# A change to a kernel

A Trainium2 kernel in raw Bass. Each change is traced through the code before it is run; then its result is given, and at the end why.

## The inputs

From the reference program:

~~~python
kernel_name = 'mk_pixart_seq_d2_seqx_r8_73e909'
~~~

The reference program's inputs, by name, type and shape:

~~~text
x: float32 [2, 512, 128]
ctx_1024: float32 [2, 77, 128]
cond_1024: float32 [2, 128]
L0_xcond_ln1_g: float32 [128]
L0_xcond_ln1_b: float32 [128]
L0_xcond_aff1_w: float32 [128, 256]
L0_xcond_aff1_b: float32 [256]
L0_xcond_ln2_g: float32 [128]
L0_xcond_ln2_b: float32 [128]
L0_xcond_aff2_w: float32 [128, 256]
L0_xcond_aff2_b: float32 [256]
L0_xcond_sa_qw: float32 [128, 128]
L0_xcond_sa_qb: float32 [128]
L0_xcond_sa_kw: float32 [128, 128]
L0_xcond_sa_kb: float32 [128]
L0_xcond_sa_vw: float32 [128, 128]
L0_xcond_sa_vb: float32 [128]
L0_xcond_sa_ow: float32 [128, 128]
L0_xcond_sa_ob: float32 [128]
L0_xcond_ca_qw: float32 [128, 128]
L0_xcond_ca_qb: float32 [128]
L0_xcond_ca_kw: float32 [128, 128]
L0_xcond_ca_kb: float32 [128]
L0_xcond_ca_vw: float32 [128, 128]
L0_xcond_ca_vb: float32 [128]
L0_xcond_ca_ow: float32 [128, 128]
L0_xcond_ca_ob: float32 [128]
L0_xcond_ffn_w1: float32 [128, 512]
L0_xcond_ffn_b1: float32 [512]
L0_xcond_ffn_w2: float32 [512, 128]
L0_xcond_ffn_b2: float32 [128]
L1_xcond_ln_gamma: float32 [128]
L1_xcond_ln_beta: float32 [128]
L1_xcond_Wq: float32 [128, 128]
L1_xcond_Wk: float32 [128, 128]
L1_xcond_Wv: float32 [128, 128]
L1_xcond_router_W: float32 [384, 3]
L1_xcond_router_b: float32 [3]
L1_xcond_e_w1: float32 [3, 384, 256]
L1_xcond_e_b1: float32 [3, 256]
L1_xcond_e_w2: float32 [3, 256, 128]
L1_xcond_e_b2: float32 [3, 128]
L1_xcond_gate_w1: float32 [384, 128]
L1_xcond_gate_b1: float32 [128]
L1_xcond_gate_w2: float32 [128, 128]
L1_xcond_gate_b2: float32 [128]
L1_xcond_out_w: float32 [128, 128]
L1_xcond_out_b: float32 [128]
~~~

## The kernel

This version passes the check below. Parts that the changes do not touch are left out, as marked.

~~~python
from contextlib import ExitStack
import concourse.bass as bass
from concourse import mybir
F32 = mybir.dt.float32
BF16 = mybir.dt.bfloat16
ALU = mybir.AluOpType
ACT = mybir.ActivationFunctionType
AX = mybir.AxisListType
B, L, D = 2, 512, 128
H, DH = 16, 8
LC = 77
DFF = 512
P = 128
QT = L // P
E, RH = 3, 256
RC = RH // P
NE = E * RC + 1
NF = DFF // P
EPS = 1e-5
SCALE = 1.0 / (DH ** 0.5)
SCALE1 = D ** -0.5
HEADS = 4
GROUPS = H // HEADS
PARTS = 3
Q_RUNS = [(0, 3), (1, 2), (2, 1)]
K_RUNS = [(None, 3), (None, 2), (None, 1)]
STACK_DMAS = 16 * 3
STRIP_DMAS = 16 * 2
STACK = 6 * DH
STRIP = 64
VECTORS = [("ln1_g", 1), ("ln1_b", 1), ("aff1_b", 2), ("ln2_g", 1), ("ln2_b", 1), ("aff2_b", 2),
           ("sa_qb", 1), ("sa_kb", 1), ("sa_vb", 1), ("sa_ob", 1), ("ca_qb", 1), ("ca_kb", 1),
           ("ca_vb", 1), ("ca_ob", 1), ("ffn_b1", DFF // P), ("ffn_b2", 1), ("ln_gamma", 1),
           ("ln_beta", 1), ("e_b1", E * RC), ("gate_b1", 1), ("gate_b2", 1), ("out_b", 1),
           ("cond", B)]
EARLY = [("vec", sum(n for _, n in VECTORS)), ("aff1_w", 2 * D), ("sa_qw", D), ("sa_kw", D),
         ("sa_vw", D)]
LATE = [("ctxT", B * LC), ("ca_kw", D), ("ca_vw", D), ("Wk", D), ("WqT", D), ("Wv", D),
        ("sa_ow", D), ("ca_qw", D), ("ca_ow", D), ("aff2_w", 2 * D), ("ffn_w1", DFF),
        ("ffn_w2", DFF), ("router_W", 3 * E), ("e_w1", 3 * E * RH), ("e_w2", E * RC * D),
        ("gate_w1", 3 * D), ("gate_w2", D), ("out_w", D)]
def places(fields):
    at, out = 0, {}
    for name, n in fields:
        out[name] = at
        at += n
    return out, at
VEC_AT, _ = places(VECTORS)
EARLY_AT, EARLY_N = places(EARLY)
LATE_AT, LATE_N = places(LATE)
SELF, CROSS = 0, 1
TWO_ONES = 1 + 0x3F80 / 2 ** 23
EVENTS = (4 * QT, 4)
WARM = 8
ROUND = ("M", 0, 1, "M", "V", "M", 2, "M", 3)
WITH_V = ROUND.index("V")
RING = GROUPS
HIDDEN_RING = (3, 6)
def plan():
    steps = []
    units = [(kind, b, g) for kind in (SELF, CROSS) for b in range(B) for g in range(GROUPS)]
    rounds = [(u, kt) for u in units for kt in range(QT if u[0] == SELF else 1)]
    todo = [(u, e) for u in units for e in range(EVENTS[u[0]])]
    due = {}
    reach = 2 * GROUPS
    def maxima(last_unit):
        if todo and units.index(todo[0][0]) < last_unit:
            u, e = todo.pop(0)
            steps.append(("maxima", u, e))
            if e == EVENTS[u[0]] - 1:
                steps.append(("split",) + u)
    def put(n, place, step):
        due.setdefault((n, place), []).append(step)
    def flush(warms):
        for where in sorted(due):
            for step in due[where]:
                if step[0] in ("natural", "turn", "project"):
                    steps.append(("open", warms))
                if step[0] != "reach":
                    steps.append(step)
        due.clear()
        steps.append(("open", warms))
    for _ in range(EVENTS[SELF]):
        maxima(1)
    steps.append(("mrows",) + units[0])
    for _ in range(WARM):
# ... lines 87 to 90 left out
        at = units.index(unit)
# ... lines 92 to 164 left out
    return steps
def hidden(b, first, end):
    return [(half, b, c) for c in range(first, end) for half in ("hidden_x", "hidden_ev")]
def counts(steps):
    seen, out = {}, []
    for s in steps:
        k = s[0]
        out.append(seen.get(k, 0))
        seen[k] = out[-1] + 1
    return out
def block_program(nc, x_nat, x_T, early, late, router_b, e_b2, out_T):
    steps = plan()
    nth = counts(steps)
    TURNS = {"mrows": "mT_out", "natural": "o_out", "turn": "oT_out", "project": "x_out",
             "queries": "rest_qx"}
    bank_reader, before = [], None
# ... lines 181 to 191 left out
    ROUNDS = sum(s[0] == "scores" for s in steps) // HEADS
# ... lines 193 to 196 left out
    with ExitStack() as ctx:
        def sb(name, shape, dt=F32):
            return ctx.enter_context(nc.sbuf_tensor(name, shape, dt))
        def psum(name, shape, dt=F32):
            return ctx.enter_context(nc.psum_tensor(name, shape, dt))
        def sem(name):
            return ctx.enter_context(nc.semaphore(name))
# ... lines 204 to 210 left out
        ident16 = sb("ident16", [P, P], BF16)
# ... lines 212 to 218 left out
        lnA = sb("lnA", [P, 2, B])
        lnB = sb("lnB", [P, 2, B])
        normed = sb("normed", [P, B * QT, D])
        xnT = sb("xnT", [P, B, L])
        QS = sb("QS", [P, B, H // 2, L], BF16)
        KS = sb("KS", [P, B, H // 2, L], BF16)
        QX = sb("QX", [P, B, H // 2, L], BF16)
        KX = sb("KX", [P, H // 2, B * LC], BF16)
        part = sb("part", [P, 2, PARTS, L], BF16)
        rest = sb("rest", [P, 2, L])
        partx = sb("partx", [P, PARTS, B * LC], BF16)
        restx = sb("restx", [P, B * LC])
        VS = sb("VS", [P, B * QT, H, 32])
        VX = sb("VX", [LC, B, H, 32])
        PT = sb("PT", [P, 2, HEADS, L])
# ... lines 234 to 237 left out
        U = sb("U", [P, 2, L])
        rden = sb("rden", [P, 2, QT, 8])
        O = sb("O", [P, QT, D])
        OT = sb("OT", [P, L])
# ... lines 242 to 263 left out
        S = psum("S", [P, 3, 512])
        ST = psum("ST", [P, 3, 512])
        UP = psum("UP", [P, 512])
        MB = psum("MB", [P, 512])
        MB16 = MB[:, :].bitcast(BF16)
        def bank(b, i):
            n = 4 * b + i
            if n < 4:
                return ST[:, n, :] if n < 3 else S[:, 2, :]
            return [S[:, 0, :], S[:, 1, :], UP[:, :], MB[:, :]][n - 4]
        def mlp_bank(b, c):
            return S[:, c % 2, :] if b == 0 else bank(b, c)
        def mlp_out_bank(b):
            return S[:, 0, :] if b == 0 else bank(b, 3)
        def norm_bank(site, b, i):
            return S[:, i, :] if (site, b) == (1, 0) else bank(b, i)
        def hidden_bank(b, c):
            if b == 0:
                return bank(0, c % HIDDEN_RING[0])
            return [bank(1, 0), bank(1, 1), bank(0, 2), bank(0, 3), bank(0, 0), bank(0, 1)][c % HIDDEN_RING[1]]
        scr_q = nc.dram_tensor("scr_q", [2 * B, 6, P, L], BF16, kind="Internal").ap()
        scr_k = nc.dram_tensor("scr_k", [B, 6, P, L], BF16, kind="Internal").ap()
        scr_kx = nc.dram_tensor("scr_kx", [6, P, B * LC], BF16, kind="Internal").ap()
        def ve(name, i=0, n=1):
            at = EARLY_AT["vec"] + VEC_AT[name] + i
            return w_early[:, at:at + n]
        def we(name, i=0, n=D):
            at = EARLY_AT[name] + i * D
            return w_early[:, at:at + n]
        def wl(name, i=0, n=D):
            at = LATE_AT[name] + i * D
            return w_late[:, at:at + n]
        names = """ld_x ld_early ld_xT ld_late ld_small consts ones_set zeros_set
            aff_ready aff_out stats_out rstd_in rstd_out bn_out normed_out normT_ready xnT_out0 xnT_out1
            q_ready k_ready v_ready q1_out k1_out v_out q2_out k2_out rest_q rest_k q3_out k3_out
            stack_q0 stack_q1 stack_k0 stack_k1 stack_qx0 stack_qx1 stack_kx strips_0 strips_1 strips_qx0 strips_qx1
            ctx_ready ctx_v_ready kx1_out kx_rest kx2_out kx3_out strips_kx vx_out kT1_out v1_out
            mod_step kfold_out small_ready small_out
            s_ready max_out negm_out mp1 mp2 mparts mrows_ready mT_out mrows_in0 mrows_in1
            st_ready exp_out u_ready u_out nat_ready rden_out o_out turn_ready oT_out
            proj_ready x_out qx_ready qx1_out rest_qx qx2_out qx3_out
            n_ready n_stats n_aggr n_var n_rstd n_normed nT_ready nT_out0 nT_out1
            f_ready f_out f2_ready x3_out l_s_ready l_max l_sub l_exp l_sum l_rec l_p l_pT l_pT_out
            l_ev l_ev_out r_ready r_lg r_mx r_sub r_exp r_sum r_rec r_p r_pT r_pT_out
            e_ready e_out pb_ready e_scaled e2_ready rt_out g2_ready g_out d_ready d_out y_out
            stored""".split()
        s = {n: sem(n) for n in names}
        block = ctx.enter_context(nc.Block())
        @block.sync
        def _(sp):
            sp.dma_start(xn[:, :, :], x_nat).then_inc(s["ld_x"], 16)
            sp.dma_start(w_early[:, :], early).then_inc(s["ld_early"], 16)
            sp.dma_start(w_late[:, :], late).then_inc(s["ld_late"], 16)
            sp.dma_start(xT[:, :, :], x_T).then_inc(s["ld_xT"], 16)
            sp.dma_start(rb_row[:, :], router_b).then_inc(s["ld_small"], 16)
            sp.dma_start(b2_rows[:, :], e_b2).then_inc(s["ld_small"], 16)
            def stack(scr, dense, runs, done):
                at = 0
                for first, times in runs:
                    if first is None:
                        src = dense[:, 0:times, :]
                    else:
                        src = dense[:, first:first + 1, :].to_broadcast([P, times, dense.shape[2]])
                    sp.dma_start(scr[at:at + times].rearrange("i p t -> p i t"), src).then_inc(done, 16)
                    at += times
            def strips(dst, scr, done):
                for q in range(2):
                    sp.dma_start(dst[STRIP * q:STRIP * q + STACK].rearrange("p k t -> p (k t)"),
                                 scr[:, 64 * q:64 * q + 64, :].rearrange("i (d k) t -> i d (k t)", d=DH)
                                 ).then_inc(done, 16)
            for b in range(B):
                sp.wait_ge(s["q3_out"], b + 1)
                stack(scr_q[b], part[:, 0, :, :], Q_RUNS, s[f"stack_q{b}"])
                sp.wait_ge(s["k3_out"], b + 1)
                stack(scr_k[b], part[:, 1, :, :], K_RUNS, s[f"stack_k{b}"])
                if b == 0:
                    sp.wait_ge(s["ones_set"], 2)
                sp.wait_ge(s[f"stack_q{b}"], STACK_DMAS)
                strips(QS[:, b, :, :], scr_q[b], s[f"strips_{b}"])
                sp.wait_ge(s[f"stack_k{b}"], STACK_DMAS)
                strips(KS[:, b, :, :], scr_k[b], s[f"strips_{b}"])
                if b == 0:
                    sp.wait_ge(s["kx3_out"], 1)
                    stack(scr_kx, partx[:, :, :], K_RUNS, s["stack_kx"])
            sp.wait_ge(s["stack_kx"], STACK_DMAS)
            strips(KX[:, :, :], scr_kx, s["strips_kx"])
            for i, step in enumerate(steps):
                if step[0] == "mrows":
                    kind, b, g = step[1:]
                    n = nth[i]
                    sp.wait_ge(s["mT_out"], n + 1)
                    dst = QS if kind == SELF else QX
                    for q in range(2):
                        row = STRIP * q + STACK
                        sp.dma_start(dst[row:row + PARTS, b, 2 * g:2 * g + 2, :],
                                     mT[2 * PARTS * q:2 * PARTS * (q + 1), n % 2, :]
                                     ).then_inc(s[f"mrows_in{n % 2}"], 16)
                elif step[0] == "queries":
                    b = step[1]
                    sp.wait_ge(s["qx3_out"], b + 1)
                    stack(scr_q[B + b], part[:, 0, :, :], Q_RUNS, s[f"stack_qx{b}"])
                    sp.wait_ge(s[f"stack_qx{b}"], STACK_DMAS)
                    strips(QX[:, b, :, :], scr_q[B + b], s[f"strips_qx{b}"])
            for b in range(B):
                sp.wait_ge(s["y_out"], b + 1)
                sp.dma_start(out_T[b], dT[:, b, :]).then_inc(s["stored"], 16)
            sp.wait_ge(s["stored"], 16 * B)
        @block.gpsimd
        def _(pool):
            g = nc.gpsimd
            g.memset(ident[:, :], 0.0).then_inc(s["zeros_set"], 1)
            g.memset(ident16[:, :], 0.0).then_inc(s["zeros_set"], 1)
            g.memset(pick[:, :, :], 0.0).then_inc(s["zeros_set"], 1)
            g.memset(half[:, :], -0.5).then_inc(s["zeros_set"], 1)
            g.memset(ones_row[:, :], 1.0).then_inc(s["consts"], 1)
            pool.wait_ge(s["zeros_set"], 4)
            for t in (ident, ident16):
                g.affine_select(out=t[:, :], in_=t[:, :], compare_op=ALU.not_equal, fill=1.0, base=0,
                                pattern=[[-1, P]], channel_multiplier=1).then_inc(s["consts"], 1)
            g.affine_select(out=pick[:, :, :], in_=pick[:, :, :], compare_op=ALU.not_equal, fill=1.0,
                            base=0, pattern=[[-1, E], [0, P]], channel_multiplier=1).then_inc(s["consts"], 1)
            for t in (KS[:, :, :, :], KX[:, :, :]):
                g.memset(t.bitcast(F32), TWO_ONES).then_inc(s["ones_set"], 1)
            pool.wait_ge(s["rstd_in"], 1)
            g.tensor_tensor(rstd[:, :], rstd[:, :], half[:, :], ALU.pow).then_inc(s["rstd_out"], 1)
# ... lines 389 to 400 left out
                    pool.wait_ge(s["max_out"], event_at[(k, b, grp), EVENTS[k] - 1] + 1)
                    if n >= RING:
                        pool.wait_ge(s["mrows_ready"], n - RING + 1)
                    g.tensor_copy(mpart[:, sl, :, :, 0, :], negm[:, sl, :, :, :]).then_inc(s["mp1"], 1)
                    pool.wait_ge(s["mp1"], 2 * n + 1)
                    g.tensor_tensor(mrest[:, sl, :, :, :], negm[:, sl, :, :, :], mpart[:, sl, :, :, 0, :], ALU.subtract).then_inc(s["mp1"], 1)
                    pool.wait_ge(s["mp1"], 2 * n + 2)
                    g.tensor_copy(mpart[:, sl, :, :, 1, :], mrest[:, sl, :, :, :]).then_inc(s["mp2"], 1)
                    pool.wait_ge(s["mp2"], n + 1)
                    g.tensor_tensor(mpart[:, sl, :, :, 2, :], mrest[:, sl, :, :, :], mpart[:, sl, :, :, 1, :], ALU.subtract).then_inc(s["mparts"], 1)
                elif step[0] == "norm":
                    b = step[2]
                    pool.wait_ge(s["n_var"], nth[i] + 1)
                    g.tensor_tensor(rstd[:, b * QT:(b + 1) * QT], rstd[:, b * QT:(b + 1) * QT],
                                    half[:, b * QT:(b + 1) * QT], ALU.pow).then_inc(s["n_rstd"], 1)
        @block.tensor
        def _(pe):
            mm = nc.tensor.matmul
            pe.wait_ge(s["consts"], 4)
            pe.wait_ge(s["ld_early"], 16)
            cond = ve("cond", 0, B)
            for i in range(2):
                last = mm(MB[:, B * i:B * i + B], we("aff1_w", i), cond, start=True, stop=True)
            last.then_inc(s["aff_ready"], 1)
            for b in range(B):
                for t in range(QT):
                    pe.wait_ge(s["normed_out"], b * QT + t + 1)
                    last = nc.tensor.transpose(ST[:, b, t * P:(t + 1) * P], normed[:, b * QT + t, :], ident[:, :])
                last.then_inc(s["normT_ready"], 1)
            for b in range(B):
                pe.wait_ge(s[f"xnT_out{b}"], 1)
                mm(ST[:, 2 * b, :] if b else S[:, 0, :], we("sa_qw"), xnT[:, b, :], start=True, stop=True).then_inc(s["q_ready"], 1)
                mm(S[:, 1 + b, :], we("sa_kw"), xnT[:, b, :], start=True, stop=True).then_inc(s["k_ready"], 1)
                if b:
                    pe.wait_ge(s["v_out"], 2)
                for t in range(QT):
                    last = mm(UP[:, t * P:(t + 1) * P], xnT[:, b, t * P:(t + 1) * P], we("sa_vw"), start=True, stop=True)
                last.then_inc(s["v_ready"], 1)
            pe.wait_ge(s["ld_late"], 16)
            ctxT = wl("ctxT", 0, B * LC)
            pe.wait_ge(s["aff_out"], 1)
            mm(MB[:, 0:B * LC], wl("ca_kw"), ctxT, start=True, stop=True)
            mm(MB[:, B * LC:2 * B * LC], wl("Wk"), ctxT, start=True, stop=True).then_inc(s["ctx_ready"], 1)
            for b in range(B):
                c = ctxT[:, b * LC:(b + 1) * LC]
                mm(ST[0:LC, 0, b * D:(b + 1) * D], c, wl("ca_vw"), start=True, stop=True)
                last = mm(ST[0:LC, 0, (B + b) * D:(B + b + 1) * D], c, wl("Wv"), start=True, stop=True)
            last.then_inc(s["ctx_v_ready"], 1)
            pe.wait_ge(s["kT1_out"], 1)
            mm(ST[:, 1, 0:B * LC], wl("WqT"), kT1[:, :], start=True, stop=True)
            at = B * LC
            for i in range(2):
                mm(ST[:, 1, at + B * i:at + B * i + B], wl("aff2_w", i), cond, start=True, stop=True)
            at += 2 * B
            mm(ST[:, 1, at:at + 1], wl("sa_ow"), ve("sa_vb"), start=True, stop=True)
            mm(ST[:, 1, at + 1:at + 2], wl("ca_ow"), ve("ca_vb"), start=True, stop=True)
            at += 2
            for c in range(E * RC + 1):
                w = e_w1(wl, c, 2)
                mm(ST[:, 1, at + B * c:at + B * c + B], w, cond, start=True, stop=True)
            at += B * (E * RC + 1)
            pe.wait_ge(s["ld_small"], 32)
            for b in range(B):
                o = ST[:, 1, at + E * b:at + E * b + E]
                mm(o, cond[:, b:b + 1].to_broadcast([P, P]), router_w(w_late, 2), start=True, stop=False)
                last = mm(o, ones_row[:, :], rb_row[:, :], start=False, stop=True)
            last.then_inc(s["small_ready"], 1)
# ... lines 468 to 497 left out
            def scores(unit, kt, n, j):
# ... lines 499 to 510 left out
                if kind == SELF:
                    mm(ST[:, k % 3, :], KS[r, b, block, kt * P:(kt + 1) * P], QS[r, b, block, :],
                       start=True, stop=True).then_inc(s["st_ready"], 1)
                else:
                    mm(ST[0:LC, k % 3, :], KX[r, block, b * LC:(b + 1) * LC], QX[r, b, block, :],
                       start=True, stop=True).then_inc(s["st_ready"], 1)
            def values(unit, kt, n):
                kind, b, g = unit
                nk = QT if kind == SELF else 1
                first = g % 2 == 0 and kt == 0
                final = g % 2 == 1 and kt == nk - 1
                w = (kind * B + b) * 2 + g // 2
# ... lines 523 to 539 left out
            for i, step in enumerate(steps):
# ... lines 541 to 605 left out
                elif kind == "ffn1":
# ... lines 607 to 611 left out
                    elif b == 0 and c >= 2:
                        pe.wait_ge(s["f_out"], c - 1)
                    mm(mlp_bank(b, c), wl("ffn_w1", c), xnT[:, b, :], start=True, stop=True).then_inc(s["f_ready"], 1)
                elif kind == "ffn2":
                    b, c = step[1:]
# ... lines 617 to 620 left out
                elif kind == "context":
# ... lines 622 to 625 left out
                    for t in range(QT):
                        last = mm(bank(b, 2)[:, t * LC:(t + 1) * LC], xnT[:, b, t * P:(t + 1) * P],
                                  kfold[:, b * LC:(b + 1) * LC], start=True, stop=True)
                    last.then_inc(s["l_s_ready"], 1)
# ... lines 630 to 639 left out
                elif kind == "router":
                    b = step[1]
                    pe.wait_ge(s["l_ev_out"], b + 1)
                    for t in range(QT):
                        o = bank(b, 3)[:, t * E:(t + 1) * E]
                        mm(o, xnT[:, b, t * P:(t + 1) * P], router_w(w_late, 0), start=True, stop=False)
                        last = mm(o, evT[:, b, t * P:(t + 1) * P], router_w(w_late, 1), start=False, stop=True)
                    last.then_inc(s["r_ready"], 1)
                elif kind == "hidden_x":
# ... lines 649 to 655 left out
                    elif b == 1 and c == 5:
                        pe.wait_ge(s["d_out"], 1)
                    mm(hidden_bank(b, c), e_w1(wl, c, 0), xnT[:, b, :], start=True, stop=False)
                elif kind == "hidden_ev":
                    b, c = step[1:]
# ... lines 661 to 669 left out
                    b = step[1]
                    pe.wait_ge(s["e_out"], (b + 1) * NE)
                    pe.wait_ge(s["r_pT_out"], b + 1)
                    for e in range(E):
                        mm(bank(b, e), pick[:, e, :], prT[:, b, :], start=True, stop=True).then_inc(s["pb_ready"], 1)
                    mm(bank(b, 3), b2_rows[:, :], prT[:, b, :], start=True, stop=False)
                elif kind == "combine":
                    b, c = step[1:]
                    pe.wait_ge(s["e_scaled"], b * E * RC + c + 1)
                    last = mm(bank(b, 3), wl("e_w2", c), eh[:, b, c, :], start=False, stop=(c == E * RC - 1))
                    if c == E * RC - 1:
                        last.then_inc(s["e2_ready"], 1)
                elif kind == "out":
                    b = step[1]
                    mm(bank(b, 0), wl("gate_w2"), eh[:, b, E * RC, :], start=True, stop=True).then_inc(s["g2_ready"], 1)
                    pe.wait_ge(s["rt_out"], b + 1)
                    mm(bank(b, 1), wl("out_w"), rtT[:, b, :], start=True, stop=True).then_inc(s["d_ready"], 1)
        @block.scalar
        def _(act):
            a = nc.scalar.activation
            def first_part(ps, bias, dense, out_sem):
                a(dense, ps, ACT.Identity, bias=bias).then_inc(out_sem, 1)
            act.wait_ge(s["ld_early"], 16)
            act.wait_ge(s["aff_out"], 1)
            act.wait_ge(s["normT_ready"], 2)
            a(xnT[:, 1, :], ST[:, 1, :], ACT.Identity, bias=lnB[:, 0, 1:2], scale=lnA[:, 0, 1:2]).then_inc(s["xnT_out1"], 1)
            def values_out(b):
                act.wait_ge(s["v_ready"], b + 1)
                act.wait_ge(s["ones_set"], 8)
                dst = VS[:, b * QT:(b + 1) * QT, :, :].rearrange("p a (r s j) c -> p (a r) s j c", s=2, j=HEADS)
                src = UP[:, :].rearrange("p (ar s j d) -> p ar s j d", s=2, j=HEADS, d=DH)
                for sl in range(2):
                    nc.scalar.copy(dst[:, :, sl, :, 16 * sl:16 * sl + DH], src[:, :, sl, :, :]).then_inc(s["v_out"], 1)
            act.wait_ge(s["q_ready"], 1)
            first_part(S[:, 0, :], ve("sa_qb"), part[:, 0, 0, :], s["q1_out"])
            act.wait_ge(s["k_ready"], 1)
            first_part(S[:, 1, :], ve("sa_kb"), part[:, 1, 0, :], s["k1_out"])
            values_out(0)
            values_out(1)
            act.wait_ge(s["ctx_ready"], 1)
            nc.scalar.copy(kT1[:, :], MB[:, B * LC:2 * B * LC]).then_inc(s["kT1_out"], 1)
            first_part(MB[:, 0:B * LC], ve("ca_kb"), partx[:, 0, :], s["kx1_out"])
            act.wait_ge(s["ctx_v_ready"], 1)
            dst = VX[:, :, :, :].rearrange("p a (r s j) c -> p (a r) s j c", s=2, j=HEADS)
            src = ST[0:LC, 0, 0:B * D].rearrange("p (ar s j d) -> p ar s j d", s=2, j=HEADS, d=DH)
            for sl in range(2):
                nc.scalar.copy(dst[:, :, sl, :, 16 * sl:16 * sl + DH], src[:, :, sl, :, :]).then_inc(s["vx_out"], 1)
            nc.scalar.copy(v1[:, :, :], ST[0:LC, 0, B * D:2 * B * D].rearrange("p (b d) -> p b d", b=B)).then_inc(s["v1_out"], 1)
            act.wait_ge(s["stack_q0"], STACK_DMAS)
            first_part(ST[:, 2, :], ve("sa_qb"), part[:, 0, 0, :], s["q1_out"])
            act.wait_ge(s["stack_k0"], STACK_DMAS)
            first_part(S[:, 2, :], ve("sa_kb"), part[:, 1, 0, :], s["k1_out"])
            for i, step in enumerate(steps):
                kind = step[0]
                if kind == "exps":
                    unit, kt, n, j = step[1:]
                    rows = P if unit[0] == SELF else LC
                    if n >= 2 and j == 0:
                        act.wait_ge(s["u_ready"], n - 1)
                    k = HEADS * n + j
                    act.wait_ge(s["st_ready"], k + 1)
                    a(PT[0:rows, n % 2, j, :], ST[0:rows, k % 3, :], ACT.Exp, scale=SCALE).then_inc(s["exp_out"], 1)
                elif kind == "mrows":
                    n = nth[i]
                    act.wait_ge(s["mrows_ready"], n + 1)
                    if n >= 2:
                        act.wait_ge(s[f"mrows_in{n % 2}"], 32 * (n // 2))
                    nc.scalar.copy(mT[:, n % 2, :], MB16[0:PARTS * HEADS, 0:L]).then_inc(s["mT_out"], 1)
                elif kind == "gather":
                    n = nth[i]
                    unit_n = last_round(steps, step)
                    act.wait_ge(s["u_ready"], unit_n + 1)
                    if n >= 2:
                        act.wait_ge(s["nat_ready"], n - 1)
                    nc.scalar.copy(U[:, n % 2, :], UP[:, :]).then_inc(s["u_out"], 1)
                elif kind == "turn":
                    act.wait_ge(s["turn_ready"], nth[i] + 1)
                    if nth[i]:
                        act.wait_ge(s["proj_ready"], nth[i])
                    nc.scalar.copy(OT[:, :], MB[:, :]).then_inc(s["oT_out"], 1)
                elif kind == "queries":
                    b = step[1]
                    act.wait_ge(s["qx_ready"], b + 1)
                    act.wait_ge(s["stack_qx0"] if b else s["stack_q1"], STACK_DMAS)
                    first_part(MB[:, :], ve("ca_qb"), part[:, 0, 0, :], s["qx1_out"])
                elif kind == "norm_back":
                    site, b = step[1:]
                    act.wait_ge(s["nT_ready"], norm_nth[site, b] + 1)
                    if site == 0:
                        scale, bias = lnA[:, 1, b:b + 1], lnB[:, 1, b:b + 1]
                    else:
                        scale, bias = ve("ln_gamma"), ve("ln_beta")
                    a(xnT[:, b, :], norm_bank(site, b, 1), ACT.Identity, bias=bias, scale=scale).then_inc(s[f"nT_out{b}"], 1)
                elif kind == "ffn1":
                    b, c = step[1:]
                    act.wait_ge(s["f_ready"], b * NF + c + 1)
                    a(hT[:, b, c, :], mlp_bank(b, c), ACT.Gelu, bias=ve("ffn_b1", c)).then_inc(s["f_out"], 1)
                elif kind == "context":
                    b = step[1]
                    act.wait_ge(s["l_sub"], b + 1)
                    a(s1[:, b, :, :], s1[:, b, :, :], ACT.Exp, scale=SCALE1).then_inc(s["l_exp"], 1)
                elif kind == "context_probs":
                    b = step[1]
                    act.wait_ge(s["l_pT"], b + 1)
                    nc.scalar.copy(p1T[:, b, :], bank(b, 3)[0:LC, :]).then_inc(s["l_pT_out"], 1)
                elif kind == "context_value":
                    b = step[1]
                    act.wait_ge(s["l_ev"], b + 1)
                    nc.scalar.copy(evT[:, b, :], bank(b, 2)).then_inc(s["l_ev_out"], 1)
                elif kind == "router":
                    b = step[1]
                    act.wait_ge(s["r_sub"], b + 1)
                    a(lg[:, b, :, :], lg[:, b, :, :], ACT.Exp).then_inc(s["r_exp"], 1)
                elif kind == "hidden_ev":
                    b, c = step[1:]
                    act.wait_ge(s["e_ready"], nth[i] + 1)
                    a(eh[:, b, c, :], hidden_bank(b, c), ACT.Silu, bias=hbias[:, c, b:b + 1]).then_inc(s["e_out"], 1)
                elif kind == "out":
                    b = step[1]
                    act.wait_ge(s["g2_ready"], b + 1)
                    a(gT[:, b, :], bank(b, 0), ACT.Sigmoid, bias=ve("gate_b2")).then_inc(s["g_out"], 1)
        @block.vector
        def _(dve):
            v = nc.vector
            dve.wait_ge(s["ld_x"], 16)
            for t in range(B * QT):
                v.bn_stats(stats[:, t, :], xn[:, t, :]).then_inc(s["bn_out"], 1)
            for t in range(B * QT):
                dve.wait_ge(s["bn_out"], t + 1)
                last = v.bn_aggr(mv[:, t, :], stats[:, t, :])
            last.then_inc(s["stats_out"], 1)
            dve.wait_ge(s["stats_out"], 1)
            v.tensor_scalar(rstd[:, :], mv[:, :, 1], EPS, None, ALU.add).then_inc(s["rstd_in"], 1)
            dve.wait_ge(s["aff_ready"], 1)
            modulation(dve, v, s, aff, lnA, lnB, MB[:, 0:2 * B], ve, 0, "aff1_b", "ln1_g", "ln1_b", s["aff_out"])
            dve.wait_ge(s["rstd_out"], 1)
            for t in range(B * QT):
                v.tensor_scalar(normed[:, t, :], xn[:, t, :], mv[:, t, 0:1], rstd[:, t:t + 1],
                                ALU.subtract, ALU.mult).then_inc(s["normed_out"], 1)
            dve.wait_ge(s["normT_ready"], 1)
            dve.wait_ge(s["aff_out"], 1)
            v.tensor_scalar(xnT[:, 0, :], ST[:, 0, :], lnA[:, 0, 0:1], lnB[:, 0, 0:1], ALU.mult, ALU.add).then_inc(s["xnT_out0"], 1)
            def later_parts(ps, bias, dense, rem, n, outs):
                first, r, second, third = [s[x] for x in outs]
                dve.wait_ge(first, n)
                v.scalar_tensor_tensor(rem, ps, bias, dense[:, 0, :], ALU.add, ALU.subtract).then_inc(r, 1)
                dve.wait_ge(r, n)
                v.tensor_copy(dense[:, 1, :], rem).then_inc(second, 1)
                dve.wait_ge(second, n)
                v.tensor_tensor(dense[:, 2, :], rem, dense[:, 1, :], ALU.subtract).then_inc(third, 1)
            Q_OUTS = ("q1_out", "rest_q", "q2_out", "q3_out")
            K_OUTS = ("k1_out", "rest_k", "k2_out", "k3_out")
            later_parts(S[:, 0, :], ve("sa_qb"), part[:, 0, :, :], rest[:, 0, :], 1, Q_OUTS)
            later_parts(S[:, 1, :], ve("sa_kb"), part[:, 1, :, :], rest[:, 1, :], 1, K_OUTS)
            later_parts(MB[:, 0:B * LC], ve("ca_kb"), partx[:, :, :], restx[:, :], 1,
                        ("kx1_out", "kx_rest", "kx2_out", "kx3_out"))
            dve.wait_ge(s["small_ready"], 1)
            v.tensor_copy(kfold[:, :], ST[:, 1, 0:B * LC]).then_inc(s["kfold_out"], 1)
            at = B * LC
            modulation(dve, v, s, aff, lnA, lnB, ST[:, 1, at:at + 2 * B], ve, 1, "aff2_b", "ln2_g", "ln2_b", s["aff_out"])
            at += 2 * B
            v.tensor_tensor(csa[:, 0:1], ST[:, 1, at:at + 1], ve("sa_ob"), ALU.add)
            v.tensor_tensor(csa[:, 1:2], ST[:, 1, at + 1:at + 2], ve("ca_ob"), ALU.add)
            at += 2
            for b in range(B):
                hp = ST[:, 1, at:at + B * NE].rearrange("p (c b) -> p c b", b=B)
                v.tensor_tensor(hbias[:, 0:NE - 1, b], hp[:, 0:NE - 1, b], ve("e_b1", 0, NE - 1), ALU.add)
                v.tensor_tensor(hbias[:, NE - 1:NE, b], hp[:, NE - 1:NE, b], ve("gate_b1"), ALU.add)
            at += B * NE
            v.tensor_copy(rbias[:, :, :], ST[:, 1, at:at + B * E].rearrange("p (b e) -> p b e", b=B)).then_inc(s["small_out"], 1)
            later_parts(ST[:, 2, :], ve("sa_qb"), part[:, 0, :, :], rest[:, 0, :], 2, Q_OUTS)
            later_parts(S[:, 2, :], ve("sa_kb"), part[:, 1, :, :], rest[:, 1, :], 2, K_OUTS)
            for i, step in enumerate(steps):
                kind = step[0]
# ... lines 844 to 856 left out
                elif kind == "normalise":
# ... lines 858 to 865 left out
                    for sl in range(2):
                        o = O[:, :, :].rearrange("p t (r s j d) -> p t r s j d", r=2, s=2, j=HEADS)[:, :, r, sl, :, :]
                        rd = rden[:, n % 2, :, :].rearrange("p t (j s) -> p t j s", s=2)[:, :, :, sl]
                        last = v.tensor_tensor(o, t4[:, :, :, sl, 0:DH],
                                               rd.unsqueeze(3).to_broadcast([P, QT, HEADS, DH]), ALU.mult)
                    last.then_inc(s["o_out"], 1)
                elif kind == "residual":
# ... lines 873 to 875 left out
                    if n == 0:
                        dve.wait_ge(s["ld_xT"], 16)
                    v.scalar_tensor_tensor(xT[:, b, :], MB[:, :], csa[:, k:k + 1], xT[:, b, :], ALU.add, ALU.add).then_inc(s["x_out"], 1)
                elif kind == "rests":
                    b = step[1]
                    later_parts(MB[:, :], ve("ca_qb"), part[:, 0, :, :], rest[:, 0, :], b + 1,
                                ("qx1_out", "rest_qx", "qx2_out", "qx3_out"))
                elif kind == "norm":
                    site, b = step[1:]
# ... lines 885 to 893 left out
                    dve.wait_ge(s["n_aggr"], n + 1)
                    v.tensor_scalar(rstd[:, b * QT:(b + 1) * QT], mv[:, b * QT:(b + 1) * QT, 1], EPS, None, ALU.add).then_inc(s["n_var"], 1)
                elif kind == "norm_back":
                    site, b = step[1:]
                    dve.wait_ge(s["n_rstd"], norm_nth[site, b] + 1)
                    for t in range(QT):
                        k = b * QT + t
                        last = v.tensor_scalar(normed[:, k, :], norm_bank(site, b, 0)[:, t * P:(t + 1) * P], mv[:, k, 0:1],
                                               rstd[:, k:k + 1], ALU.subtract, ALU.mult)
                    last.then_inc(s["n_normed"], 1)
                elif kind == "ffn2" and step[2] == NF - 1:
                    b = step[1]
                    dve.wait_ge(s["f2_ready"], b + 1)
                    v.scalar_tensor_tensor(xT[:, b, :], mlp_out_bank(b), ve("ffn_b2"), xT[:, b, :], ALU.add, ALU.add).then_inc(s["x3_out"], 1)
                elif kind == "context":
                    b = step[1]
# ... lines 910 to 912 left out
                    dve.wait_ge(s["l_max"], b + 1)
                    v.tensor_tensor(s1[:, b, :, :], sc, mx1[:, b, :].unsqueeze(2).to_broadcast([P, QT, LC]), ALU.subtract).then_inc(s["l_sub"], 1)
                elif kind == "context_probs":
                    b = step[1]
                    dve.wait_ge(s["l_exp"], b + 1)
                    v.tensor_reduce(sum1[:, b, :], s1[:, b, :, :], AX.X, ALU.add).then_inc(s["l_sum"], 1)
                    dve.wait_ge(s["l_sum"], b + 1)
                    v.reciprocal(rec1[:, b, :], sum1[:, b, :]).then_inc(s["l_rec"], 1)
                    dve.wait_ge(s["l_rec"], b + 1)
                    v.tensor_tensor(s1[:, b, :, :], s1[:, b, :, :], rec1[:, b, :].unsqueeze(2).to_broadcast([P, QT, LC]), ALU.mult).then_inc(s["l_p"], 1)
                elif kind == "router":
                    b = step[1]
                    dve.wait_ge(s["r_ready"], b + 1)
                    v.tensor_tensor(lg[:, b, :, :], bank(b, 3)[:, 0:QT * E].rearrange("p (t e) -> p t e", t=QT),
                                    rbias[:, b, :].unsqueeze(1).to_broadcast([P, QT, E]), ALU.add).then_inc(s["r_lg"], 1)
                    dve.wait_ge(s["r_lg"], b + 1)
                    v.tensor_reduce(rmx[:, b, :], lg[:, b, :, :], AX.X, ALU.max).then_inc(s["r_mx"], 1)
                    dve.wait_ge(s["r_mx"], b + 1)
                    v.tensor_tensor(lg[:, b, :, :], lg[:, b, :, :], rmx[:, b, :].unsqueeze(2).to_broadcast([P, QT, E]), ALU.subtract).then_inc(s["r_sub"], 1)
                elif kind == "router_probs":
                    b = step[1]
                    dve.wait_ge(s["r_exp"], b + 1)
                    v.tensor_reduce(rsum[:, b, :], lg[:, b, :, :], AX.X, ALU.add).then_inc(s["r_sum"], 1)
                    dve.wait_ge(s["r_sum"], b + 1)
                    v.reciprocal(rrec[:, b, :], rsum[:, b, :]).then_inc(s["r_rec"], 1)
                    dve.wait_ge(s["r_rec"], b + 1)
                    v.tensor_tensor(lg[:, b, :, :], lg[:, b, :, :], rrec[:, b, :].unsqueeze(2).to_broadcast([P, QT, E]), ALU.mult).then_inc(s["r_p"], 1)
                    dve.wait_ge(s["r_pT"], b + 1)
                    v.tensor_copy(prT[:, b, :], bank(b, 3)[0:E, :]).then_inc(s["r_pT_out"], 1)
                elif kind == "spread":
                    b = step[1]
                    for e in range(E):
                        dve.wait_ge(s["pb_ready"], b * E + e + 1)
                        for c in range(RC):
                            k = e * RC + c
                            v.tensor_tensor(eh[:, b, k, :], eh[:, b, k, :], bank(b, e), ALU.mult).then_inc(s["e_scaled"], 1)
                elif kind == "routed":
                    b = step[1]
                    dve.wait_ge(s["e2_ready"], b + 1)
                    v.tensor_copy(rtT[:, b, :], bank(b, 3)).then_inc(s["rt_out"], 1)
                elif kind == "out":
                    b = step[1]
                    dve.wait_ge(s["d_ready"], b + 1)
                    dve.wait_ge(s["g_out"], b + 1)
                    v.scalar_tensor_tensor(dT[:, b, :], bank(b, 1), ve("out_b"), gT[:, b, :], ALU.add, ALU.mult).then_inc(s["d_out"], 1)
                    dve.wait_ge(s["d_out"], b + 1)
                    v.tensor_tensor(dT[:, b, :], dT[:, b, :], xT[:, b, :], ALU.add).then_inc(s["y_out"], 1)
def e_w1(wl, c, part):
    if c == E * RC:
        return wl("gate_w1", part)
    return wl("e_w1", (part * E + c // RC) * RC + c % RC)
def router_w(w_late, part):
    at = LATE_AT["router_W"] + part * E
    return w_late[:, at:at + E]
def last_round(steps, gather):
    _, kind, b, r = gather
    return max(s[3] for s in steps if s[0] == "values" and s[1] == (kind, b, 2 * r + 1))
def modulation(dve, v, s, aff, lnA, lnB, ps, ve, site, bias, g, bb, out_sem):
    for i in range(2):
        last = v.tensor_scalar(aff[:, site, i, :], ps[:, B * i:B * i + B], ve(bias, i), None, ALU.add)
    last.then_inc(s["mod_step"], 1)
    dve.wait_ge(s["mod_step"], 2 * site + 1)
    v.tensor_scalar(lnA[:, site, :], aff[:, site, 0, :], ve(g), None, ALU.mult)
    v.tensor_scalar(lnB[:, site, :], aff[:, site, 0, :], ve(bb), None, ALU.mult).then_inc(s["mod_step"], 1)
    dve.wait_ge(s["mod_step"], 2 * site + 2)
    v.tensor_tensor(lnB[:, site, :], lnB[:, site, :], aff[:, site, 1, :], ALU.add).then_inc(out_sem, 1)
def kernel(**inputs):
    import numpy as np
# ... lines 981 to 983 left out
    dense = np.arange(D).reshape(2, H // 2, DH).transpose(0, 2, 1).reshape(-1)
# ... lines 985 to 988 left out
    for k in ("sa", "ca"):
        a[k + "_vw"], a[k + "_vb"], a[k + "_ow"] = a[k + "_vw"][:, order], a[k + "_vb"][order], a[k + "_ow"][order]
    def wide(w):
        n = w.shape[0] // P
        return w.reshape(n, P, -1).transpose(1, 0, 2).reshape(P, -1)
# ... lines 994 to 1008 left out
    args = [nc.dram_tensor(k, v.shape, mybir.dt.from_np(v.dtype), kind="ExternalInput").ap() for k, v in feeds.items()]
    out = nc.dram_tensor("out_T", (B, D, L), F32, kind="ExternalOutput").ap()
# ... lines 1011 to 1014 left out
~~~

## The check

Each version is built for the chip and then run in the instruction-level simulator with its race detector on. The run must end, and the outputs must be finite and agree with the reference within bounds. A version can fail by a data race, a semaphore race, a deadlock, NaN or inf, wrong values, a read of memory that it has not written, or a refusal by the build. The simulator fills memory that was never written with NaN and refuses most reads of bytes that still belong to an earlier tile.

## Change 1, to the kernel above

~~~diff
--- before.py
+++ after.py
@@ -22,8 +22,8 @@
 HEADS = 4
 GROUPS = H // HEADS
 PARTS = 3
-Q_RUNS = [(0, 3), (1, 2), (2, 1)]
-K_RUNS = [(None, 3), (None, 2), (None, 1)]
+Q_RUNS = [(0, 0, 3), (3, 1, 2), (5, 2, 1)]
+K_RUNS = [(5, None, 1), (3, None, 2), (0, None, 3)]
 STACK_DMAS = 16 * 3
 STRIP_DMAS = 16 * 2
 STACK = 6 * DH
@@ -51,6 +51,7 @@
 SELF, CROSS = 0, 1
 TWO_ONES = 1 + 0x3F80 / 2 ** 23
 EVENTS = (4 * QT, 4)
+OPENING = 6
 WARM = 8
 ROUND = ("M", 0, 1, "M", "V", "M", 2, "M", 3)
 WITH_V = ROUND.index("V")
@@ -317,25 +318,23 @@
             sp.dma_start(xT[:, :, :], x_T).then_inc(s["ld_xT"], 16)
             sp.dma_start(rb_row[:, :], router_b).then_inc(s["ld_small"], 16)
             sp.dma_start(b2_rows[:, :], e_b2).then_inc(s["ld_small"], 16)
-            def stack(scr, dense, runs, done):
-                at = 0
-                for first, times in runs:
+            def stack(scr, dense, runs, done, parts, n):
+                for at, first, times in runs:
                     if first is None:
+                        sp.wait_ge(s[parts[times - 1]], n)
                         src = dense[:, 0:times, :]
                     else:
+                        sp.wait_ge(s[parts[first]], n)
                         src = dense[:, first:first + 1, :].to_broadcast([P, times, dense.shape[2]])
                     sp.dma_start(scr[at:at + times].rearrange("i p t -> p i t"), src).then_inc(done, 16)
-                    at += times
             def strips(dst, scr, done):
                 for q in range(2):
                     sp.dma_start(dst[STRIP * q:STRIP * q + STACK].rearrange("p k t -> p (k t)"),
                                  scr[:, 64 * q:64 * q + 64, :].rearrange("i (d k) t -> i d (k t)", d=DH)
                                  ).then_inc(done, 16)
             for b in range(B):
-                sp.wait_ge(s["q3_out"], b + 1)
-                stack(scr_q[b], part[:, 0, :, :], Q_RUNS, s[f"stack_q{b}"])
-                sp.wait_ge(s["k3_out"], b + 1)
-                stack(scr_k[b], part[:, 1, :, :], K_RUNS, s[f"stack_k{b}"])
+                stack(scr_q[b], part[:, 0, :, :], Q_RUNS, s[f"stack_q{b}"], ("q1_out", "q2_out", "q3_out"), b + 1)
+                stack(scr_k[b], part[:, 1, :, :], K_RUNS, s[f"stack_k{b}"], ("k1_out", "k2_out", "k3_out"), b + 1)
                 if b == 0:
                     sp.wait_ge(s["ones_set"], 2)
                 sp.wait_ge(s[f"stack_q{b}"], STACK_DMAS)
@@ -343,8 +342,7 @@
                 sp.wait_ge(s[f"stack_k{b}"], STACK_DMAS)
                 strips(KS[:, b, :, :], scr_k[b], s[f"strips_{b}"])
                 if b == 0:
-                    sp.wait_ge(s["kx3_out"], 1)
-                    stack(scr_kx, partx[:, :, :], K_RUNS, s["stack_kx"])
+                    stack(scr_kx, partx[:, :, :], K_RUNS, s["stack_kx"], ("kx1_out", "kx2_out", "kx3_out"), 1)
             sp.wait_ge(s["stack_kx"], STACK_DMAS)
             strips(KX[:, :, :], scr_kx, s["strips_kx"])
             for i, step in enumerate(steps):
@@ -360,8 +358,7 @@
                                      ).then_inc(s[f"mrows_in{n % 2}"], 16)
                 elif step[0] == "queries":
                     b = step[1]
-                    sp.wait_ge(s["qx3_out"], b + 1)
-                    stack(scr_q[B + b], part[:, 0, :, :], Q_RUNS, s[f"stack_qx{b}"])
+                    stack(scr_q[B + b], part[:, 0, :, :], Q_RUNS, s[f"stack_qx{b}"], ("qx1_out", "qx2_out", "qx3_out"), b + 1)
                     sp.wait_ge(s[f"stack_qx{b}"], STACK_DMAS)
                     strips(QX[:, b, :, :], scr_q[B + b], s[f"strips_qx{b}"])
             for b in range(B):
@@ -422,6 +419,9 @@
             for i in range(2):
                 last = mm(MB[:, B * i:B * i + B], we("aff1_w", i), cond, start=True, stop=True)
             last.then_inc(s["aff_ready"], 1)
+            wide = ident16[:, :].unsqueeze(1).to_broadcast([P, QT, P])
+            for _ in range(OPENING):
+                mm(UP[:, :], ident16[:, :], wide, start=True, stop=True)
             for b in range(B):
                 for t in range(QT):
                     pe.wait_ge(s["normed_out"], b * QT + t + 1)
@@ -691,8 +691,8 @@
                 a(dense, ps, ACT.Identity, bias=bias).then_inc(out_sem, 1)
             act.wait_ge(s["ld_early"], 16)
             act.wait_ge(s["aff_out"], 1)
-            act.wait_ge(s["normT_ready"], 2)
-            a(xnT[:, 1, :], ST[:, 1, :], ACT.Identity, bias=lnB[:, 0, 1:2], scale=lnA[:, 0, 1:2]).then_inc(s["xnT_out1"], 1)
+            act.wait_ge(s["normT_ready"], 1)
+            a(xnT[:, 0, :], ST[:, 0, :], ACT.Identity, bias=lnB[:, 0, 0:1], scale=lnA[:, 0, 0:1]).then_inc(s["xnT_out0"], 1)
             def values_out(b):
                 act.wait_ge(s["v_ready"], b + 1)
                 act.wait_ge(s["ones_set"], 8)
@@ -808,7 +808,7 @@
                                 ALU.subtract, ALU.mult).then_inc(s["normed_out"], 1)
             dve.wait_ge(s["normT_ready"], 1)
             dve.wait_ge(s["aff_out"], 1)
-            v.tensor_scalar(xnT[:, 0, :], ST[:, 0, :], lnA[:, 0, 0:1], lnB[:, 0, 0:1], ALU.mult, ALU.add).then_inc(s["xnT_out0"], 1)
+            v.tensor_scalar(xnT[:, 1, :], ST[:, 1, :], lnA[:, 0, 1:2], lnB[:, 0, 1:2], ALU.mult, ALU.add).then_inc(s["xnT_out1"], 1)
             def later_parts(ps, bias, dense, rem, n, outs):
                 first, r, second, third = [s[x] for x in outs]
                 dve.wait_ge(first, n)
~~~

### Trace

1. The diff, in order.
 - `Q_RUNS`/`K_RUNS` become triples (at, first, times), with the K runs reversed.
 - `OPENING = 6` is new.
 - `stack` takes `parts, n` and waits per run on the q/k/kx/qx 1-2-3 `_out` semaphores. Four call sites lose their single wait on the third part. Buffers: `part`, `partx`, `scr_q`, `scr_k`, `scr_kx`.
 - The tensor queue gains six matmuls into `UP` from `ident16`, before the transposes.
 - Scalar's first activation moves from batch 1 to batch 0: its wait goes from `normT_ready` 2 to 1, it reads ST bank 0 and increments `xnT_out0`.
 - Vector's `tensor_scalar` moves from batch 0 to batch 1: it reads ST bank 1 and increments `xnT_out1`. Its wait line is not touched.

2. Do the run tables write the same rows? Old Q: rows 0-2 part 0, rows 3-4 part 1, row 5 part 2. New Q triples (0,0,3), (3,1,2), (5,2,1) give the same. Old K: rows 0-2 parts 0,1,2; rows 3-4 parts 0,1; row 5 part 0. New K: (5,None,1) puts part 0 in row 5, (3,None,2) parts 0,1 in rows 3-4, (0,None,3) parts 0,1,2 in rows 0-2. The rows are the same and disjoint. Three DMAs of 16 still make `STACK_DMAS` = 48.

3. Does each run wait for what it reads? Q, b=0: run 0 waits `q1_out` 1, run 1 `q2_out` 1, run 2 `q3_out` 1. K run (5,None,1) waits `parts[0]` = `k1_out`; (3,None,2) waits `k2_out`; (0,None,3) waits `k3_out`. Part 0 is written by Scalar and part 1 by Vector, and `later_parts` does `dve.wait_ge(first, n)` before the remainder and `dve.wait_ge(r, n)` before the copy. `k2_out` = 1 therefore follows `k1_out` = 1. At b=1 the thresholds are 2, with one increment per batch from a single engine. The same holds for kx with n=1 and qx with b+1.

4. Could an early DMA still be reading `part` when it is overwritten? Scalar waits `act.wait_ge(s["stack_q0"], STACK_DMAS)` before the second `part[:, 0, 0, :]`, and likewise `stack_k0`, then `stack_q1` and `stack_qx0` for the cross queries. Vector's writes of parts 1 and 2 come after `q1_out` 2, which follows that wait. The full count of 48 is only reached when all three DMAs have landed. Those waits cover the earlier start. As for a deadlock, the sync queue blocks on Q part 3 and then K part 1; the producers Scalar and Vector need nothing from the batch-0 stacks before making them. No cycle appears.

5. The opening matmuls. `ident16` is written by a memset and by `affine_select`, and `pe.wait_ge(s["consts"], 4)` counts ones_row, ident, ident16 and pick: 1+2+1 = 4, all of them. Both operands are bf16 and in SBUF. The moving operand is [P, 4, 128] = 512 columns with a source step of 0, and the output is 512 fp32 = one bank. `UP` has no other user this early: the next is the `sa_vw` matmuls on the same queue with `start=True`, read only after `v_ready`. The Trainium skill's TensorE page says matmuls start and complete in program order, so the overwrite is ordered.

6. Scalar's new activation. It needs ST bank 0 complete. The tensor loop is `for b` / `for t in range(QT)` with `last.then_inc(s["normT_ready"], 1)` after t=3 of each b. Value 1 means that the four transposes into `ST[:, 0, :]` are done. `lnA`/`lnB` come through `aff_out` 1. The read is ordered. The tensor queue then writes bank 1, a different bank. The next write of ST bank 0 (`ctx_v`) comes after the tensor queue's wait on `xnT_out0`. This half is sound.

7. Vector's new instruction reads `ST[:, 1, :]`. Which value of `normT_ready` covers that bank? Bank 1 is written at b=1: t=0 waits `normed_out` 5, t=3 waits 8, and only then does `normT_ready` become 2. The context lines before the read are `dve.wait_ge(s["normT_ready"], 1)` and `dve.wait_ge(s["aff_out"], 1)`. The first is met after b=0, t=3. `aff_out` is Vector's own increment from `modulation`, made from `aff_ready`, which precedes every transpose on the tensor queue. Neither says anything about b=1.

8. Does anything else order them? Vector has already issued all eight `normed` instructions before the wait, so `normed_out` goes to 8 without any feedback from the transposes. Between that loop and the read there is no wait other than the two above. The old code had Scalar wait for 2 before reading bank 1; that wait was lowered to 1 and none took its place on Vector. So at value 1 the tensor queue starts transposes 5 to 8 into `ST[:, 1, 0:512]` while Vector may read the same 512 columns: a read with no order against four writes, in one bank on the same partitions. The Trainium skill's PSUM page names this pair, a TensorE write with a VectorE read on one bank and quadrant, as `PSUM_COLLISION`.

9. Could timing hide it? With the opening matmuls delaying the tensor queue, the `normed` values are probably ready early, so transposes 5 to 8 run right after 4, in the window where Vector is released. Even if they happened to finish, nothing would establish the order, and the detector goes by order. Bank 1 has no earlier writer, so columns read too soon would be unwritten NaN, a later face of the same fault.

10. Remaining: the tensor queue reads `xnT[:, 1, :]` after `xnT_out1` 1, now incremented by Vector, and `xnT[:, 0, :]` after `xnT_out0` 1 from Scalar. Each has one increment, so there is no semaphore ambiguity.

11. Weighing: the stack reordering and the opening matmuls hold on the printed lines. The swap of batches between Scalar and Vector left Vector's threshold at 1 where bank 1 needs 2. The forecast is a data race on `ST[:, 1, :]` between the b=1 transposes and Vector's `tensor_scalar`, with NaN as the less likely first report.

Verdict before the run: it fails with a data race (chance of passing: 3 in 100).

### Result

The version failed with a data race.

~~~text
PsumBankConflict: PSUM bank conflict (core 0): DVE READ(ST) and the earlier PE WRITE(ST) both use PSUM bank 4, partitions 0-31, and nothing orders them: the earlier instruction is PE instruction #14 and engine DVE is only synchronized with PE instructions through #12.
Prior Instruction I-374 :  PE Matmult wait:S[normed_out]>=6 out=[dt.float32@ST_set+640:[[1536, 128], [1, 128]]] in=[dt.float32@ident_set:[[128, 128], [1, 128]], dt.float32@normed_set+640:[[1024, 128], [1, 128]]] start_tensor_calc=True stop_tensor_calc=True is_transpose=True tile_size=(128, 128) tile_position=(0, 0) 
Current Instruction I-2775 : DVE TensorScalarPtr wait:S[aff_out]>=1 out=[dt.float32@xnT_set+512:[[1024, 128], [1, 512]]] in=[dt.float32@ST_set+512:[[1536, 128], [1, 512]], dt.float32@lnA_set+1:[[4, 128], [1, 1]], dt.float32@lnB_set+1:[[4, 128], [1, 1]]] op0=AluOpType.mult reverse0=False op1=AluOpType.add reverse1=False apply_transpose=False is_tensor_scalar_addr=False is_scalar_tensor_tensor=False is_tensor_tensor_scan=False negate_second_output=False  update:S[xnT_out1]++1
~~~

## Trying a fix

Steps 7 and 8 found this. The message's DVE read is the `tensor_scalar` on `ST[:, 1, :]`; PE #14 is the b=1, t=1 transpose, waiting `normed_out` 6. Vector is ordered only through #12, the fourth b=0 transpose, because its `normT_ready` threshold stayed at 1; bank 1 needs 2.

~~~diff
--- before.py
+++ after.py
@@ -807,5 +807,5 @@
                 v.tensor_scalar(normed[:, t, :], xn[:, t, :], mv[:, t, 0:1], rstd[:, t:t + 1],
                                 ALU.subtract, ALU.mult).then_inc(s["normed_out"], 1)
-            dve.wait_ge(s["normT_ready"], 1)
+            dve.wait_ge(s["normT_ready"], 2)
             dve.wait_ge(s["aff_out"], 1)
             v.tensor_scalar(xnT[:, 1, :], ST[:, 1, :], lnA[:, 0, 1:2], lnB[:, 0, 1:2], ALU.mult, ALU.add).then_inc(s["xnT_out1"], 1)
~~~

`normT_ready` reaches 2 on the last b=1 transpose, so all four writes of `ST[:, 1, :]` precede Vector's read. The tensor queue needs only `normed_out` up to 8 for that, and Vector issues all eight before this wait, so no cycle arises. Scalar's wait for 1 covers its own bank 0. The remaining risk is a second fault in the per-run stack waits or the opening matmuls, which trace steps 2 to 5 found ordered. Chance of passing: 85 in 100.

The patched version passed the check.

The pass confirms that a threshold of 2 closes the race in the simulator; the patched version was not run on a chip. The patch cures the fault: Vector now waits for the last of the batch-1 transposes that it reads, and for nothing beyond them. It keeps the whole change and gives up only the unordered overlap. No other printed wait needs mending for this slip, since Scalar's value 1 covers bank 0.

## Why change 1 failed

The deciding rule is that the reader must be ordered after the last write whose result it needs; that bank 1 needs a count of 2 follows from the code. In PSUM, accesses by two engines to one bank and quadrant must be ordered even where their bytes differ, and the message reports the fault in that form; here the bytes are also the same. In the passing kernel, Scalar read this bank after `act.wait_ge(s["normT_ready"], 2)`, and that wait protected it. The Trainium skill's PSUM page adds that a colliding reader mostly gets wrong data. A chip is therefore exposed whenever the two overlap; not run.

The trace in hindsight. The forecast was right. Steps 7 and 8 decided it, and the message bears out both. Step 9's timing remark was a guess, but the verdict did not rest on it; the message does show that a batch-1 transpose was issued before the read. The pass of the patched version, which still has the new stack order, the opening matmuls and Scalar's batch-0 activation, agrees with steps 2 to 6 in the simulator.

To carry over. When a change swaps which batch each of two engines reads from a PSUM tensor filled in order under one counting semaphore, recompute each engine's threshold from the bank it now reads. A wait line that the diff leaves untouched needs this as much as an edited one.
